# A change to a kernel

A Trainium2 kernel in raw Bass. Each change is traced through the code before it is run; then its result is given, and at the end why.

## The inputs

The reference program's inputs, by name, type and shape:

~~~text
x: float32 [32, 64, 256]
ctx_2048: float32 [32, 64, 256]
mask_1xSxS2_ff0: float32 [1, 64, 64]
L0_attn_Wq: float32 [256, 256]
L0_attn_Wk: float32 [256, 128]
L0_attn_Wv: float32 [256, 128]
L0_attn_Wo: float32 [256, 256]
L0_attn_lam_q1: float32 [8]
L0_attn_lam_k1: float32 [8]
L0_attn_lam_q2: float32 [8]
L0_attn_lam_k2: float32 [8]
L0_attn_g: float32 [16]
L0_xattn_W: float32 [64, 64]
L0_ffn_select_weight: float32 [8, 256, 8]
L0_ffn_select_mean_diff: float32 [8, 256]
L0_ffn_imp_center: float32 [8]
L0_ffn_imp_slope: float32 [8]
L0_ffn_lora_update: float32 [8, 256, 8]
L0_ffn_lora_degen: float32 [8, 256, 8]
L0_ffn_bias_w: float32 [8, 256]
L0_ffn_debias_w: float32 [8, 256]
L1_attn_A_log: float32 [32]
L1_attn_D: float32 [32]
L1_attn_B_w: float32 [64, 256]
L1_attn_B_b: float32 [64]
L1_attn_C_w: float32 [64, 256]
L1_attn_C_b: float32 [64]
L1_attn_dt_w: float32 [32, 256]
L1_attn_dt_b: float32 [32]
L1_attn_out_w: float32 [256, 256]
L1_attn_out_b: float32 [256]
L1_xattn_Wq: float32 [256, 2048]
L1_xattn_bq: float32 [2048]
L1_xattn_Wk: float32 [256, 512]
L1_xattn_bk: float32 [512]
L1_xattn_Wv: float32 [256, 512]
L1_xattn_bv: float32 [512]
L1_xattn_Wo: float32 [2048, 256]
L1_xattn_qn_w: float32 [128]
L1_xattn_kn_w: float32 [128]
L1_ffn_Wg: float32 [8, 256, 256]
L1_ffn_Wu: float32 [8, 256, 256]
L1_ffn_Wd: float32 [8, 256, 256]
L1_ffn_Ga: float32 [2, 256, 64]
L1_ffn_Gb: float32 [2, 64, 256]
L1_ffn_Ua: float32 [2, 256, 64]
L1_ffn_Ub: float32 [2, 64, 256]
L1_ffn_Da: float32 [2, 256, 64]
L1_ffn_Db: float32 [2, 64, 256]
L1_ffn_Wr: float32 [256, 8]
L1_ffn_temperature: float32 [1]
~~~

## The kernel

This version passes the check below. Parts that the changes do not touch are left out, as marked.

~~~python
import math
from contextlib import ExitStack
import numpy as np
import concourse.bass as bass
from concourse import mybir
F32 = mybir.dt.float32
F32R = mybir.dt.float32r
BF16 = mybir.dt.bfloat16
ALU = mybir.AluOpType
ACT = mybir.ActivationFunctionType
AX = mybir.AxisListType
P = 128
BATCH, SEQ, E = 32, 64, 256
TILES = BATCH * SEQ // P
# ... lines 15 to 20 left out
class Core:
    def __init__(self, nc, ctx, dram):
        self.nc, self.ctx, self.dram = nc, ctx, dram
        self.psum = ctx.enter_context(nc.psum_tensor("psum", [P, 8, 512], F32))
# ... lines 25 to 28 left out
    def sb(self, name, shape, dtype=F32):
        return self.ctx.enter_context(self.nc.sbuf_tensor(name, shape, dtype))
    def sem(self, name):
        self.semaphores.append(self.nc.alloc_semaphore(name=name))
        return self.semaphores[-1]
# ... lines 34 to 41 left out
def keep_clock(core, bank, count):
    for _ in range(count):
        core.nc.tensor.matmul(core.psum[:, bank, 0:P], core.ident[:], core.ident[:], start=True, stop=True)
class RowNorm:
    def __init__(self, core, stage, scope, count=TILES):
        nc = core.nc
        sb = lambda name, shape: scope.enter_context(nc.sbuf_tensor(f"{stage}_{name}", shape, F32))
        self.core, self.count = core, count
        self.sum2, self.half = sb("sum2", [P, count]), sb("half", [P, count])
# ... lines 51 to 79 left out
class FirstRows:
    PARTS = 4
    def __init__(self, core):
        self.core = core
        self.x_loaded = core.sems("x_loaded", self.PARTS)
        self.ident_loaded = core.sem("ident_loaded")
        self.stats_done = core.sem("first_stats_done")
    def groups(self):
        per = TILES // self.PARTS
        return [slice(g * per, (g + 1) * per) for g in range(self.PARTS)]
    def load(self, sp, g):
        core, tiles = self.core, self.groups()[g]
# ... lines 92 to 95 left out
        core, tiles = self.core, self.groups()[g]
# ... lines 97 to 100 left out
C_HEADS, C_HD = 8, 8
HALF_HEADS = C_HEADS // 2
PARTS = 3
K_TERMS = (0, 0, 0, 1, 1, 2)
TERMS = len(K_TERMS)
# ... lines 106 to 111 stand in the diff
def head_at(place):
    return place % LANES * HALF_HEADS + place // LANES
class FeatureStacks:
    def __init__(self, core, scope):
        sb = lambda name, shape, dt=F32: scope.enter_context(core.nc.sbuf_tensor(f"stacks_{name}", shape, dt))
# ... lines 117 to 122 stand in the diff
        to = self.dram[name].rearrange("(a d) g f -> a g d f", d=C_HD)[term, bass.ts(tile, 2 * C_HEADS)]
        return sp.dma_start(to, part)
    def load(self, sp, name, stack, tile, slot, done):
        of = self.dram[name][:, bass.ts(tile, 2 * C_HEADS), :].rearrange("p (b l h) f -> p b l (h f)", b=2, l=LANES)
        for lane in range(LANES):
            sp.dma_start(stack[LANE * lane:LANE * lane + MAX_ROW, slot].rearrange("p b h f -> p b (h f)"), of[:, :, lane]).then_inc(done, 16)
    def load_q(self, sp, tile, slot, done):
        of = self.dram["q_parts"][:, bass.ts(tile, 2 * C_HEADS), :].rearrange("p (b l h) f -> p b l (h f)", b=2, l=LANES)
        for lane in range(LANES):
            first = LANE * lane
            for a in range(PARTS):
# ... lines 134 to 139 stand in the diff
D_DV = 2 * D_HD
SWAP_HALVES = [lane ^ (D_HD // 2) for lane in range(32)]
LAMBDA_INIT = 0.8 - 0.6 * math.exp(-0.3 * 12)
RMS_EPS = 1e-6
def differential_attention(core, stacks):
    nc, dram, ps, ident = core.nc, core.dram, core.psum, core.ident
    with ExitStack() as scope:
        sb = lambda name, shape, dt=F32: scope.enter_context(nc.sbuf_tensor(f"da_{name}", shape, dt))
        sem = lambda name: core.sem(f"da_{name}")
# ... lines 149 to 175 left out
        first_ln = RowNorm(core, "first", scope, RING)
        context = sb("context", [P, TILES, E])
        k_parts, k_rest = sb("k_parts", [P, TILES, PARTS, E], BF16), sb("k_rest", [P, E])
# ... lines 179 to 185 left out
        scored, top_raw, top_ready, shifted, exp_done, probsT_psum, probsT_ready = (
            core.sems("da_" + n, 2) for n in ("scored", "top_raw", "top_ready", "shifted", "exp_done", "probsT_psum", "probsT_ready"))
# ... lines 188 to 192 left out
        ones_loaded, zeros_set, k_highs, k_step, k_split, k_stored = (
            sem(n) for n in ("ones_loaded", "zeros_set", "k_highs", "k_step", "k_split", "k_stored"))
        first_scaled, q_rows_ready, q_highs, q_step, q_split, q_stored, stacked = (
            sem(n) for n in ("first_scaled", "q_rows_ready", "q_highs", "q_step", "q_split", "q_stored", "stacked"))
# ... lines 197 to 202 stand in the diff
        def pipeline(eng, turn):
            first, last = 1, TILES - 3
            for t in range(-3, first):
                turn(t, lambda k: 0 <= k < TILES)
            with eng.Fori(first, NORM_TURN) as t:
                turn(t, lambda k: True)
            for t in range(NORM_TURN, last):
                turn(t, lambda k: True)
            for t in range(last, TILES + 1):
                turn(t, lambda k: 0 <= k < TILES)
        def started(t, first):
            return not isinstance(t, int) or t >= first
        def at(t, turn):
            return isinstance(t, int) and t == turn
        @block.sync
        def _(sp):
# ... lines 219 to 222 left out
            for g in range(1, first_rows.PARTS):
# ... lines 224 to 232 left out
            for lane in range(LANES):
                sp.dma_start(stacks.k_stack[LANE * lane + MAX_ROW:LANE * lane + STACK_ROWS].rearrange("p r b h f -> p (r b h f)"), dram["fa_ones"]).then_inc(ones_loaded, 16)
            def store_keys(n):
                sp.wait_ge(k_split, n + 1)
                for term, a in enumerate(K_TERMS):
                    stacks.store(sp, "k_parts", n, term, k_parts[:, n, a]).then_inc(k_stored, 16)
# ... lines 239 to 241 left out
            for n in range(RING):
                sp.wait_ge(q_split, n + 1)
                for a in range(PARTS):
                    stacks.store(sp, "q_parts", n, a, stacks.parts[:, n, a]).then_inc(q_stored, 16)
# ... lines 246 to 259 stand in the diff
            sp.wait_ge(first_rows.ident_loaded, 16)
        @block.gpsimd
        def _(pool):
# ... lines 263 to 268 left out
            nc.gpsimd.memset(stacks.zeros[:], 0.0).then_inc(zeros_set, 1)
            pool.wait_ge(zeros_set, 1)
            def split_keys(n):
# ... lines 272 to 274 left out
                nc.gpsimd.tensor_tensor(k_parts[:, n, 1], k_rest[:], stacks.zeros[:], ALU.add).then_inc(k_step, 1)
                pool.wait_ge(k_step, 2 * n + 2)
                nc.gpsimd.tensor_tensor(k_parts[:, n, 2], k_rest[:], k_parts[:, n, 1], ALU.subtract).then_inc(k_split, 1)
            def split_queries(n):
# ... lines 279 to 282 left out
                nc.gpsimd.tensor_tensor(q_rest[:], q_rows[:, n], stacks.parts[:, n, 0], ALU.subtract).then_inc(q_step, 1)
                pool.wait_ge(q_step, 2 * n + 1)
                nc.gpsimd.tensor_tensor(stacks.parts[:, n, 1], q_rest[:], stacks.zeros[:], ALU.add).then_inc(q_step, 1)
                pool.wait_ge(q_step, 2 * n + 2)
                nc.gpsimd.tensor_tensor(stacks.parts[:, n, 2], q_rest[:], stacks.parts[:, n, 1], ALU.subtract).then_inc(q_split, 1)
            def turn(t, valid):
                if valid(t):
# ... lines 290 to 295 left out
                    for half in range(2):
                        rows = slice(64 * half, 64 * half + 64)
# ... lines 298 to 307 left out
                for n in range(RING):
                    if at(t, NORM_TURN + 3 + n):
# ... lines 310 to 315 left out
        def _(act):
            act.preload_act_table_set(EXP_LN)
            lead_ln.on_scalar(act)
            def turn(t, valid):
# ... lines 320 to 325 left out
                if at(t, NORM_TURN + 1):
                    first_ln.on_scalar(act)
                for n in range(RING):
                    if at(t, NORM_TURN + 2 + n):
# ... lines 330 to 333 left out
                        nc.scalar.activation(stacks.parts[:, n, 0], core.x[:, n, :], ACT.Identity, **place).then_inc(q_highs, 1)
# ... lines 335 to 338 left out
                def exponentials(r):
                    act.wait_ge(shifted[r], t + 2)
                    nc.scalar.activation(probs[:, r], probs[:, r], ACT.Exp).then_inc(exp_done[r], 1)
                if at(t, 0):
# ... lines 343 to 375 left out
                if valid(t + 1):
                    if at(t, -1):
                        act.wait_ge(context_loaded[0], 16)
                    if at(t, 0):
# ... lines 380 to 382 left out
                if at(t, 0):
# ... lines 384 to 386 left out
        def _(dve):
# ... lines 388 to 391 left out
            dve.sem_inc(x_ready, 1)
# ... lines 393 to 400 left out
            def lambda_dots():
                dve.wait_ge(loaded, LOADS)
                nc.vector.tensor_tensor(lam_prod[:], lam_in[:, 0:2], lam_in[:, 2:4], ALU.mult).then_inc(lam_steps, 1)
                dve.wait_ge(lam_steps, 1)
# ... lines 405 to 410 stand in the diff
                dve.wait_ge(lam_steps, 2)
                nc.vector.tensor_scalar(minus_lam[:], lam[:], LAMBDA_INIT, -1.0, ALU.add, ALU.mult).then_inc(lam_ready, 1)
            def turn(t, valid):
                def maxima(r):
                    dve.wait_ge(scored[r], t + 2)
                    nc.vector.tensor_reduce(top[:, r], scores[r], AX.X, ALU.max).then_inc(top_raw[r], 1)
# ... lines 417 to 419 left out
                def shift(r):
# ... lines 421 to 423 left out
                    nc.vector.scalar_tensor_tensor(
                        probs[:, r].rearrange("p (h s) -> p h s", s=SEQ), scores[r], FLT_MAX,
                        top[:, r, :, None].to_broadcast([P, D_HEADS, SEQ]), ALU.min, ALU.subtract).then_inc(shifted[r], 1)
# ... lines 427 to 441 left out
                    nc.vector.stream_shuffle(rot_c[:], rot_b[:], SWAP_HALVES).then_inc(rot_swaps, 1)
                if valid(t + 1):
                    shift(0)
# ... lines 445 to 450 stand in the diff
                if valid(t + 2):
                    dve.wait_ge(rot_parts, t + 3)
                    dve.wait_ge(rot_swaps, t + 3)
                    nc.vector.tensor_tensor(rot[:], rot_a[:], rot_c[:], ALU.add).then_inc(rot_ready, 1)
                if valid(t - 1):
# ... lines 456 to 461 stand in the diff
                    dve.wait_ge(heads_rows, t + 1)
                    nc.vector.reciprocal(inv[:].rearrange("p r (g h) -> p r g h", h=2), sums).then_inc(inv_ready, 1)
# ... lines 464 to 475 left out
                if at(t, NORM_TURN):
                    dve.wait_ge(stats_done, RING)
                    first_ln.on_vector(dve)
                if at(t, NORM_TURN + 1):
# ... lines 480 to 485 left out
                if at(t, -1):
                    ln.on_vector(dve)
                if at(t, 0):
# ... lines 489 to 491 left out
                    lambda_dots()
                if isinstance(t, int) and t == -1:
# ... lines 494 to 502 stand in the diff
                    for half, bank in enumerate(banks):
                        rows = slice(64 * half, 64 * half + 64)
                        nc.tensor.matmul(ps[:, bank, :], causal_rows[rows], causal[rows], start=True, stop=False, skip_group_check=True)
                    for b in range(2):
                        for half, bank in enumerate(banks):
                            rows = slice(64 * half, 64 * half + 64)
                            done = nc.tensor.matmul(
                                ps[64 * b:64 * b + 64, bank, :], rot[rows, r * P + 64 * b:r * P + 64 * b + 64],
# ... lines 511 to 520 left out
                if valid(t + 1):
# ... lines 522 to 524 left out
                    if started(t, 0):
                        pe.wait_ge(shifted[0], t + 1)
# ... lines 527 to 531 left out
                        pe.wait_ge(parts_ready, t)
                    turn_probs(0)
                if valid(t + 1):
# ... lines 535 to 540 stand in the diff
                    pe.wait_ge(xn_ready, t + 4)
                    if valid(t + 2):
                        pe.wait_ge(v_kept, t + 3)
                    if valid(t + 1):
                        pe.wait_ge(shifted[0], t + 2)
# ... lines 546 to 548 left out
                if valid(t):
# ... lines 550 to 552 left out
                    for c in range(2):
# ... lines 554 to 556 left out
                        for b in range(2):
                            for j in range(4 * c, 4 * c + 4):
                                weights = probsT[:].rearrange("p r (j t) -> p r j t", t=P)[:, :, j, 64 * b:64 * b + 64]
# ... lines 560 to 567 stand in the diff
                        pe.wait_ge(shifted[0], t + 2)
                    else:
                        pe.wait_ge(x_ready, t)
# ... lines 571 to 576 stand in the diff
                        for r in range(2):
                            for g in range(2 * c, 2 * c + 2):
# ... lines 579 to 584 stand in the diff
                        done = nc.tensor.matmul(ps[:, 2, E:2 * E], attnT[:, c * P:(c + 1) * P], w_o[:, c],
                                                start=(c == 0), stop=(c == KC - 1))
                    done.then_inc(out_psum, 1)
                if valid(t + 3):
                    pe.wait_ge(xT_ready, t + 4)
                    if at(t, -3):
                        pe.wait_ge(projection_loaded, 32)
                    if at(t, -2):
# ... lines 593 to 607 left out
def feature_attention(core, stacks):
    nc, dram, ps, ident = core.nc, core.dram, core.psum, core.ident
    with ExitStack() as scope:
        sb = lambda name, shape, dt=F32: scope.enter_context(nc.sbuf_tensor(f"fa_{name}", shape, dt))
        sem = lambda name: core.sem(f"fa_{name}")
        ln = RowNorm(core, "fa", scope)
        ident_bf = sb("ident_bf", [P, P], BF16)
        w_out = sb("w_out", [P, P])
        rows = sb("rows", [P, E])
        zeros, parts, q_stack, k_stack = stacks.zeros, stacks.parts, stacks.q_stack, stacks.k_stack
# ... lines 618 to 624 stand in the diff
        probs = sb("probs", [P, 4, 2, 2, E])
        mixedT = sb("mixedT", [P, 2, E])
        inv = sb("inv", [P, 2 * C_HEADS])
        mixed = sb("mixed", [P, 2, 2, C_HEADS * C_HD])
# ... lines 629 to 634 left out
        stored, stacked, max_stacked = core.sems("fa_stored", RING), core.sems("fa_stacked", RING), core.sems("fa_max_stacked", 2)
        values_psum, values_ready, max_scored, max_taken = (sem(n) for n in ("values_psum", "values_ready", "max_scored", "max_taken"))
# ... lines 637 to 643 left out
        LOADS, STORES = (LANES + LANES * PARTS) * 16, PARTS * 16
        block = scope.enter_context(nc.Block())
        def pipeline(eng, turn):
            first, last = RING + 1, TILES - 3
            exists = lambda k: 0 <= k < TILES
            for t in range(-1, first):
                turn(t, lambda d: (t + d) % RING, lambda d: (t + d) // RING, exists)
            with eng.Fori(0, (last - first) // RING) as i:
                for r in range(RING):
                    turn(RING * i + (first + r), lambda d: (first + r + d) % RING, lambda d: i + (first + r + d) // RING, lambda k: True)
            for t in range(last, TILES + 1):
                turn(t, lambda d: (t + d) % RING, lambda d: (t + d) // RING, exists)
        assert (TILES - 3 - 1) % RING == 0
        def started(t, first):
            return not isinstance(t, int) or t >= first
        @block.sync
        def _(sp):
            sp.dma_start(ident_bf[:], dram["ident_bf"]).then_inc(loaded, 16)
            sp.dma_start(w_out[:], dram["fa_w_out"]).then_inc(loaded, 16)
            def load_context(tile, slot):
                sp.dma_start(context[:, slot], dram["ctx"][bass.ts(tile, P), :]).then_inc(context_ready[slot], 16)
            for tile in range(RING - 2):
                load_context(tile, tile)
            def max_to_stack(tile, slot, b):
                sp.wait_ge(max_rows_ready, 2 * tile + (b + 1))
                for lane in range(LANES):
                    sp.dma_start(q_stack[LANE * lane + MAX_ROW:LANE * lane + STACK_ROWS, slot, b],
                                 max_rows[PARTS * HALF_HEADS * lane:PARTS * HALF_HEADS * (lane + 1), b]).then_inc(max_stacked[b], 16)
            def load(t, slot, round):
                sp.wait_ge(scored, 8 * (t - 1))
                stacks.load_k(sp, t + 2, slot, stacked[slot])
                sp.wait_ge(stored[slot], STORES * round)
                stacks.load_q(sp, t + 2, slot, stacked[slot])
            def store(t, slot):
                sp.wait_ge(split_done, t + 1)
                for a in range(PARTS):
                    stacks.store(sp, "q_parts", t + 3, a, parts[:, slot, a]).then_inc(stored[slot], 16)
            def turn(t, ring, rounds, valid):
                if valid(t + 3):
                    if started(t, 1):
                        sp.wait_ge(values_psum, t)
                    load_context(t + 3, ring(3))
                if valid(t):
                    max_to_stack(t, ring(0), 1)
                if valid(t + 2) and started(t, 2):
                    load(t, ring(2), rounds(2))
                if valid(t + 1):
                    max_to_stack(t + 1, ring(1), 0)
                if valid(t + 3) and started(t, 1):
                    store(t, ring(3))
            pipeline(sp, turn)
# ... lines 695 to 704 stand in the diff
            def divide(tile, b):
                count = 2 * tile + (b + 1)
                dve.wait_ge(mixed_rows, count)
# ... lines 708 to 711 left out
                nc.vector.tensor_tensor(out, view[:, :, 0:C_HD].rearrange("p (q h) d -> p q h d", q=2),
                                        inv[:].rearrange("p (q h) -> p q h", q=2)[:, :, :, None].to_broadcast([P, 2, C_HEADS, C_HD]),
                                        ALU.mult).then_inc(mixed_ready, 1)
            def turn(t, ring, rounds, valid):
# ... lines 716 to 739 left out
        def _(act):
            def values_of(tile, slot):
                act.wait_ge(values_psum, tile + 1)
                nc.scalar.copy(values[:, slot, :, :, 0:C_HD],
                               ps[:, 7, 0:E].rearrange("p (k g d) -> p k g d", k=2, d=C_HD)).then_inc(values_ready, 1)
            def max_to_rows(tile, b):
                act.wait_ge(max_turned, 2 * tile + (b + 1))
                nc.scalar.copy(max_rows[0:PARTS * C_HEADS, b], ps[0:PARTS * C_HEADS, 7, 0:E]).then_inc(max_rows_ready, 1)
# ... lines 748 to 755 left out
            def turn(t, ring, rounds, valid):
# ... lines 757 to 789 left out
                if valid(t + 1):
                    if isinstance(t, int) and t == -1:
                        act.wait_ge(cleared_values, 2)
                    values_of(t + 1, ring(1))
# ... lines 794 to 799 left out
        def _(pool):
# ... lines 801 to 805 left out
            by_lane = lambda a: a.rearrange("p q (r c) -> p q r c", r=LANES)
            few_zeros = by_lane(zeros[:, 0:2 * C_HEADS].rearrange("p (q h) -> p q h", q=2))
            def split(n, slot, round):
                pool.wait_ge(rows_ready, n - 3)
                if started(n, 2 * RING):
                    pool.wait_ge(stored[slot], STORES * round - STORES)
                pool.wait_ge(split_done, n - 3)
                nc.gpsimd.tensor_tensor(parts[:, slot, 0], rows[:], zeros[:], ALU.add).then_inc(high_ready, 1)
                pool.wait_ge(high_ready, n - 3)
                nc.gpsimd.tensor_tensor(rest[:], rows[:], parts[:, slot, 0], ALU.subtract).then_inc(split_step, 1)
                pool.wait_ge(split_step, 2 * n - 7)
                nc.gpsimd.tensor_tensor(parts[:, slot, 1], rest[:], zeros[:], ALU.add).then_inc(split_step, 1)
                pool.wait_ge(split_step, 2 * n - 6)
                nc.gpsimd.tensor_tensor(parts[:, slot, 2], rest[:], parts[:, slot, 1], ALU.subtract).then_inc(split_done, 1)
            def split_max(tile, b):
                count = 2 * tile + (b + 1)
                pool.wait_ge(max_taken, 16 * tile + (8 * b + 8))
                nc.gpsimd.tensor_tensor(max_parts[:, b, :, :, 0], by_lane(neg_max[:, b]), few_zeros, ALU.add).then_inc(max_high, 1)
                pool.wait_ge(max_high, count)
                nc.gpsimd.tensor_tensor(by_lane(max_rest[:, b]), by_lane(neg_max[:, b]), max_parts[:, b, :, :, 0], ALU.subtract).then_inc(max_left, 1)
# ... lines 826 to 829 left out
            def turn(t, ring, rounds, valid):
                if valid(t + 3) and started(t, 1):
                    split(t + 3, ring(3), rounds(3))
                if isinstance(t, int) and t == -1:
                    pool.sem_inc(split_done, 1)
# ... lines 835 to 845 left out
                    nc.gpsimd.tensor_tensor(core.x[:, t - 1, :], core.x[:, t - 1, :], selu[:], ALU.add).then_inc(x_ready, 1)
                if valid(t + 1):
                    split_max(t + 1, 1)
# ... lines 849 to 858 stand in the diff
                                        q_stack[lane, slot, b, h // LANES, :], start=True, stop=True)
            def mix(tile, slot, b, half):
                pe.wait_ge(exp_done, 8 * tile + (4 * b + 2 * half + 2))
# ... lines 862 to 865 left out
                for k in range(2):
                    for c in range(4):
                        h = 4 * half + c
                        done = nc.tensor.matmul(ps[32 * c:32 * c + 32, 6, half * E:(half + 1) * E], values[:, slot, k, 8 * b + head_at(h), :],
# ... lines 870 to 878 left out
            def turn_max(tile, b):
                pe.wait_ge(max_split, 2 * tile + (b + 1))
                for q in range(2):
                    done = nc.tensor.matmul(ps[0:PARTS * C_HEADS, 7, q * P:(q + 1) * P],
                                            max_parts[:, b, q].rearrange("p r a h -> p (r a h)"), ident_bf[:], start=True, stop=True)
                done.then_inc(max_turned, 1)
            def turn(t, ring, rounds, valid):
# ... lines 886 to 907 stand in the diff
                heads(0, 0)
                if valid(t - 1):
                    mix(t - 1, ring(-1), 1, 1)
# ... lines 911 to 927 left out
                if valid(t):
                    mix(t, ring(0), 0, 0)
# ... lines 930 to 934 left out
                if valid(t):
                    mix(t, ring(0), 0, 1)
# ... lines 937 to 947 left out
                if valid(t + 1):
                    pe.wait_ge(context_ready[ring(1)], 16 * rounds(1) + 16)
                    pe.wait_ge(max_rows_ready, 2 * t + 3)
                    for k in range(2):
                        done = nc.tensor.transpose(ps[:, 7, k * P:(k + 1) * P], context[:, ring(1), k * P:(k + 1) * P], ident[:])
                    done.then_inc(values_psum, 1)
                heads(1, 3)
                if valid(t):
                    mix(t, ring(0), 1, 0)
# ... lines 957 to 959 left out
F_N, F_S, F_H = 8, 8, 8
# ... lines 961 to 968 left out
LEVELS = SEQ.bit_length() - 1
# ... lines 970 to 972 left out
class GroupNorm(RowNorm):
# ... lines 974 to 977 left out
    def moments_of(self, dve, g):
        nc, of = self.core.nc, slice(g * S_GROUP, (g + 1) * S_GROUP)
# ... lines 980 to 988 left out
    def rstd_of(self, act, g):
        nc, of = self.core.nc, slice(g * S_GROUP, (g + 1) * S_GROUP)
# ... lines 991 to 999 left out
def selected_state_space(core, staged, w_q_high, w_q_low):
    nc, dram, ps, ident = core.nc, core.dram, core.psum, core.ident
    with ExitStack() as scope:
        sb = lambda name, shape, dt=F32: scope.enter_context(nc.sbuf_tensor(f"fs_{name}", shape, dt))
        sem = lambda name: core.sem(f"fs_{name}")
# ... lines 1005 to 1008 left out
        center, slope, first = sb("center", [P, F_N]), sb("slope", [P, F_N]), sb("first", [P, F_N])
# ... lines 1010 to 1058 left out
        XT_BANK, F_BANK, DT_BANK, BACK_BANK, SPANS_BANK, TURNED_BANK, SCORES_BANK, SHIFT_BANK = 0, 2, 3, 4, 4, 6, 6, 7
        of_group = lambda g: slice(g * S_GROUP, (g + 1) * S_GROUP)
# ... lines 1061 to 1067 left out
        def pipeline(eng, turn, before):
            first = 3
            rounds = (TILES - before - first) // 2
            exists = lambda k: 0 <= k < TILES
            for t in range(-before, first):
                turn(t, lambda d: (t + d) % 2, exists)
            with eng.Fori(0, rounds) as i:
                for r in range(2):
                    turn(2 * i + (first + r), lambda d: (first + r + d) % 2, lambda k: True)
            for t in range(first + 2 * rounds, TILES + 1):
                turn(t, lambda d: (t + d) % 2, exists)
        def started(t, first):
            return not isinstance(t, int) or t >= first
        block = scope.enter_context(nc.Block())
        @block.sync
        def _(sp):
            for out, src in ((w_in[:], chunked(dram["ff_w_in"])), (debias[:], chunked(dram["ff_debias"])), (w_back[0:F_ROWS], dram["ff_w_back"]),
                             (center[:], dram["ff_center"]), (slope[:], dram["ff_slope"]), (first[:], dram["ff_first"])):
# ... lines 1086 to 1098 left out
        def _(pool):
            nc.gpsimd.memset(chosen[:], 0.0).then_inc(zeroed, 1)
            pool.wait_ge(zeroed, 1)
            def choose(g):
# ... lines 1103 to 1105 left out
                local = slice(g % 2 * S_GROUP, (g % 2 + 1) * S_GROUP)
# ... lines 1107 to 1116 left out
            def split_queries(first, last):
                for k in range(first, last):
                    columns = slice(k * Q_PIECE, (k + 1) * Q_PIECE)
# ... lines 1120 to 1150 left out
        def _(act):
# ... lines 1152 to 1195 left out
            def decays(g):
                act.wait_ge(spans_psum, g + 1)
                for k in range(2):
                    levels = slice(k * LEVELS // 2, (k + 1) * LEVELS // 2)
# ... lines 1200 to 1202 left out
            def query_highs(first, last):
                for k in range(first, last):
                    columns = slice(2 * k * Q_PIECE, 2 * (k + 1) * Q_PIECE)
# ... lines 1206 to 1264 left out
        def _(dve):
# ... lines 1266 to 1277 left out
            def shifted(g):
                if g == 0:
                    dve.wait_ge(shift_ready, 1)
                for k in range(2):
                    dve.wait_ge(f_projected, 2 * g + k + 1)
                    pair = slice(g * S_GROUP + 2 * k, g * S_GROUP + 2 * k + 2)
# ... lines 1284 to 1289 left out
            def gates(h):
                of = slice(h * HALF, (h + 1) * HALF)
# ... lines 1292 to 1300 left out
                nc.vector.tensor_reduce(raw[:], squares.rearrange("p t (n s) -> p t n s", s=F_S), AX.X, ALU.add).then_inc(gate_step, 1)
# ... lines 1302 to 1314 left out
                nc.vector.tensor_reduce(best[:, of], gate[:], AX.X, ALU.max).then_inc(gate_step, 1)
# ... lines 1316 to 1319 left out
                nc.vector.tensor_tensor(gate[:], gate[:], every(first), ALU.mult).then_inc(gate_step, 1)
                nc.vector.tensor_tensor(keep[:, of], keep[:, of], lnf.rstd[:, of], ALU.mult).then_inc(gate_step, 1)
                dve.wait_ge(gate_step, base + 13)
                nc.vector.tensor_reduce(pick[:, of], gate[:], AX.X, ALU.max).then_inc(gate_step, 1)
# ... lines 1324 to 1332 left out
            def update(g):
                for t in tiles_of(g):
                    dve.wait_ge(back, 2 * g + t % S_GROUP // 2 + 1)
                    at = t % 2 * E
                    nc.vector.scalar_tensor_tensor(core.x[:, t, :], core.x[:, t, :], keep[:, t:t + 1], ps[:, BACK_BANK + t % S_GROUP // 2, at:at + E],
# ... lines 1338 to 1360 left out
            def own_terms(g):
# ... lines 1362 to 1364 left out
                nc.vector.tensor_reduce(same_dot[:, of_group(g)], same[:], AX.X, ALU.add).then_inc(own_step, 1)
# ... lines 1366 to 1395 left out
            lnf.offset_of(slice(0, TILES)).then_inc(lnf.offsets, 1)
# ... lines 1397 to 1399 left out
            shifted(0)
            shifted(1)
            gates(0)
            shifted(2)
            shifted(3)
# ... lines 1405 to 1457 left out
        def _(pe):
# ... lines 1459 to 1477 left out
            def project_update(g):
                pe.wait_ge(xT_ready, KC * (g + 1))
                for k in range(2):
                    if g >= 2:
                        pe.wait_ge(proj_ready, 2 * (g - 2) + k + 1)
                    for at in range(2):
                        u = 2 * k + at
                        for c in range(KC):
                            done = nc.tensor.matmul(ps[:, update_bank(g) + k, at * F_IN:(at + 1) * F_IN], xT[:, g % 2, c, u * P:(u + 1) * P], w_in[:, c],
# ... lines 1487 to 1495 left out
            def back_rows(g):
# ... lines 1497 to 1499 left out
                for k in range(2):
                    if g >= 1:
                        pe.wait_ge(x_moved, S_GROUP * (g - 1) + 2 * (k + 1))
                    for at in range(2):
                        u = 2 * k + at
                        done = nc.tensor.matmul(ps[:, BACK_BANK + k, at * E:(at + 1) * E], chosenT[:, g % 2, u * P:(u + 1) * P], w_back[0:F_ROWS],
# ... lines 1506 to 1523 left out
            def score(g):
# ... lines 1525 to 1529 left out
                for u in range(S_GROUP):
                    tokens = slice(u * P, (u + 1) * P)
                    done = nc.tensor.matmul(ps[:, SCORES_BANK, tokens], b_rows[:, g % 2, tokens], c_rows[:, g % 2, tokens], start=True, stop=True)
                done.then_inc(scored, 1)
            def span(g):
# ... lines 1535 to 1539 left out
                for m in range(LEVELS):
                    k, at = SPANS_BANK + m // (LEVELS // 2), m % (LEVELS // 2)
# ... lines 1542 to 1617 left out
G_HEADS, G_KV, G_HD = 16, 4, 128
# ... lines 1619 to 1623 left out
        done = nc.tensor.matmul(out, lhsT[i], rhs[j], start=start and k == 0, stop=stop and k == 2)
    return done
def grouped_attention(core, raw, w_q_high, w_q_low):
    nc, dram, ps, ident = core.nc, core.dram, core.psum, core.ident
    with ExitStack() as scope:
        sb = lambda name, shape, dt=F32: scope.enter_context(nc.sbuf_tensor(f"ga_{name}", shape, dt))
        sem = lambda name: core.sem(f"ga_{name}")
# ... lines 1631 to 1664 left out
        scored, scoresT_ready, turned, masked, top_ready, shifted, exp_done, totals, inv_ready, probs_ready = (
            sem(n) for n in ("scored", "scoresT_ready", "turned", "masked", "top_ready", "shifted", "exp_done", "totals", "inv_ready", "probs_ready"))
# ... lines 1667 to 1671 left out
        def mixed_of(j):
            bank = 6 if j < 2 else 4
# ... lines 1674 to 1678 left out
        def pipeline(eng, turn):
            first, last = 1, TILES - 2
# ... lines 1681 to 1708 left out
        def _(pool):
# ... lines 1710 to 1717 left out
            def turn(t, valid):
# ... lines 1719 to 1730 left out
                if valid(t):
                    pool.wait_ge(top_ready, t + 1)
                    nc.gpsimd.tensor_tensor(probs[:], probs[:], top[:, :, None].to_broadcast([P, G_HEADS, SEQ]), ALU.subtract).then_inc(shifted, 1)
# ... lines 1734 to 1749 left out
        def _(act):
# ... lines 1751 to 1771 left out
            def turn(t, valid):
# ... lines 1773 to 1812 left out
                if valid(t):
                    act.wait_ge(shifted, t + 1)
# ... lines 1815 to 1840 left out
        def _(dve):
# ... lines 1842 to 1844 left out
            dve.sem_inc(x_ready, 1)
# ... lines 1846 to 1850 left out
            def query_sums(n, half):
                columns = slice(HALF * G_HD * half, HALF * G_HD * (half + 1))
                dve.wait_ge(squares_ready, 4 * n + (2 * half + 2))
                nc.vector.tensor_reduce(q_sum[:, HALF * half:HALF * (half + 1)], q_scaled[:, columns].rearrange("p (h d) -> p h d", d=G_HD),
                                        AX.X, ALU.add).then_inc(q_sums, 1)
            def key_steps(n):
# ... lines 1857 to 1859 left out
                nc.vector.tensor_reduce(k_sum[:], k_squares[:].rearrange("p (j d) -> p j d", d=G_HD), AX.X, ALU.add).then_inc(k_sums, 1)
# ... lines 1861 to 1866 left out
            def mask_scores(t, bank):
# ... lines 1868 to 1871 left out
                nc.vector.tensor_reduce(top[:], probs[:], AX.X, ALU.max).then_inc(top_ready, 1)
# ... lines 1873 to 1877 left out
            def turn(t, valid):
# ... lines 1879 to 1910 left out
                if valid(t):
                    dve.wait_ge(exp_done, t + 1)
                    nc.vector.tensor_reduce(total[:], probs[:], AX.X, ALU.add).then_inc(totals, 1)
# ... lines 1914 to 1939 left out
        def _(pe):
# ... lines 1941 to 1948 left out
            def mix(n, pair):
                bank = 4 if pair else 6
                for j in (2 * pair, 2 * pair + 1):
                    of, columns, at = slice(j * G_HD, (j + 1) * G_HD), slice(j * E, (j + 1) * E), slice((j % 2) * E, (j % 2 + 1) * E)
# ... lines 1953 to 2072 left out
M_EXPERTS, M_FF = 8, 256
# ... lines 2074 to 2078 left out
def mixture(core):
    nc, dram, ps, ident = core.nc, core.dram, core.psum, core.ident
    with ExitStack() as scope:
        sb = lambda name, shape, dt=F32: scope.enter_context(nc.sbuf_tensor(f"mo_{name}", shape, dt))
        sem = lambda name: core.sem(f"mo_{name}")
        ln = RowNorm(core, "mo", scope)
        RAW, RING, LAG, MATRICES = 2, 2, 2, 3
# ... lines 2086 to 2091 left out
        temperature, first = sb("temperature", [P, 1]), sb("first", [P, M_EXPERTS])
# ... lines 2093 to 2238 left out
        def _(dve):
# ... lines 2240 to 2253 left out
            def route(part):
# ... lines 2255 to 2274 left out
                if part == 2:
# ... lines 2276 to 2279 left out
                    nc.vector.tensor_reduce(total[:], zone[:], AX.X, ALU.add).then_inc(route_step, 1)
# ... lines 2281 to 2284 left out
                    nc.vector.tensor_reduce(best[:], near[:], AX.X, ALU.max).then_inc(route_step, 1)
# ... lines 2286 to 2288 left out
                    nc.vector.tensor_tensor(rank[:], rank[:], every(first), ALU.mult).then_inc(route_step, 1)
                    dve.wait_ge(route_step, 12)
                    nc.vector.tensor_reduce(best[:], rank[:], AX.X, ALU.max).then_inc(route_step, 1)
                if part == 3:
# ... lines 2293 to 2297 left out
                    nc.vector.tensor_reduce(best[:], gate[:], AX.X, ALU.max).then_inc(route_step, 1)
# ... lines 2299 to 2301 left out
                    nc.vector.tensor_tensor(rank[:], rank[:], every(first), ALU.mult).then_inc(route_step, 1)
                    dve.wait_ge(route_step, 18)
                    nc.vector.tensor_reduce(best[:], rank[:], AX.X, ALU.max).then_inc(route_step, 1)
                    dve.wait_ge(route_step, 19)
                    nc.vector.tensor_tensor(hot2[:], rank[:], across(best), ALU.is_equal).then_inc(route_step, 1)
                if part == 4:
# ... lines 2308 to 2312 left out
                    nc.vector.tensor_reduce(best[:], near[:], AX.X, ALU.add).then_inc(route_step, 1)
# ... lines 2314 to 2321 left out
                if part == 5:
# ... lines 2323 to 2329 left out
                    nc.vector.tensor_reduce(total[:], zone[:], AX.X, ALU.add).then_inc(route_step, 1)
# ... lines 2331 to 2496 left out
def decoder(nc, dram):
    with ExitStack() as ctx:
        for name, count in (("q_parts", PARTS), ("k_parts", TERMS)):
            dram[name] = nc.dram_tensor(name, (count * C_HD, BATCH * C_HEADS, E), BF16, kind="Internal").ap()
        core = Core(nc, ctx, dram)
        with ExitStack() as scope:
            stacks = FeatureStacks(core, scope)
# ... lines 2504 to 2565 left out
        half = 1 << level
# ... lines 2567 to 2595 left out
~~~

## The check

Each version is built for the chip and then run in the instruction-level simulator with its race detector on. The run must end, and the outputs must be finite and agree with the reference within bounds. A version can fail by a data race, a semaphore race, a deadlock, NaN or inf, wrong values, a read of memory that it has not written, or a refusal by the build. The simulator fills memory that was never written with NaN and refuses most reads of bytes that still belong to an earlier tile.

## Change 1, to the kernel above

~~~diff
--- before.py
+++ after.py
@@ -106,6 +106,7 @@
 MAX_ROW = TERMS * C_HD
 STACK_ROWS = MAX_ROW + PARTS
 LANES, LANE = 2, 64
+EARLY_MAXIMA = 10
 RING = 4
 V_COLS = 32
 SELU_SCALE, SELU_ALPHA = 1.0507009873554805, 1.6732632423543772
@@ -117,6 +118,7 @@
         self.dram = core.dram
         self.zeros = sb("zeros", [P, E])
         self.parts = sb("parts", [P, RING, PARTS, E], BF16)
+        self.neg_max = sb("neg_max", [P, 2, 2, C_HEADS])
         self.q_stack = sb("q_stack", [P, RING, 2, HALF_HEADS, E], BF16)
         self.k_stack = sb("k_stack", [P, RING, 2, HALF_HEADS, E], BF16)
     def store(self, sp, name, tile, term, part):
@@ -134,6 +136,13 @@
                 count = (PARTS - a) * C_HD
                 sp.dma_start(self.q_stack[first:first + count, slot].rearrange("p b h f -> p b (h f)"), of[0:count, :, lane]).then_inc(done, 16)
                 first += count
+    def largest(self, core, bank, slot, b, h, q):
+        lane = slice(LANE * (h % LANES), LANE * (h % LANES) + MAX_ROW)
+        return core.nc.tensor.matmul(core.psum[:, bank, q * E:(q + 1) * E], self.q_stack[lane, slot, b, h // LANES, q * P:(q + 1) * P],
+                                     self.k_stack[lane, slot, b, h // LANES, :], start=True, stop=True)
+    def take_maximum(self, core, bank, b, h):
+        return core.nc.vector.tensor_reduce(self.neg_max[:, b, :, head_at(h)], core.psum[:, bank, :].rearrange("p (q k) -> p q k", q=2),
+                                            AX.X, ALU.max, negate=True)
     def load_k(self, sp, tile, slot, done):
         self.load(sp, "k_parts", self.k_stack, tile, slot, done)
 D_HEADS, D_KV_HEADS, D_HD = 16, 8, 8
@@ -197,6 +206,7 @@
         projection_loaded, ln_offset_ready = sem("projection_loaded"), sem("ln_offset_ready")
         rot_products, rot_swaps = sem("rot_products"), sem("rot_swaps")
         first_offset = sem("first_offset")
+        first_stacked, early_scored, early_taken = sem("first_stacked"), sem("early_scored"), sem("early_taken")
         LOADS = 7 * 16
         NORM_TURN = 5
         block = scope.enter_context(nc.Block())
@@ -246,14 +256,15 @@
             sp.wait_ge(k_stored, 16 * TERMS * STORED)
             for n in range(RING):
                 sp.wait_ge(q_stored, 16 * PARTS * RING)
-                stacks.load_q(sp, n, n, stacked)
-                stacks.load_k(sp, n, n, stacked)
+                stacks.load_q(sp, n, n, stacked if n else first_stacked)
+                stacks.load_k(sp, n, n, stacked if n else first_stacked)
             for n in range(STORED, TILES):
                 store_keys(n)
             for group in context_loaded:
                 sp.wait_ge(group, 16)
             sp.wait_ge(projection_loaded, 32)
-            sp.wait_ge(stacked, 16 * (LANES + LANES * PARTS) * RING)
+            sp.wait_ge(first_stacked, 16 * (LANES + LANES * PARTS))
+            sp.wait_ge(stacked, 16 * (LANES + LANES * PARTS) * (RING - 1))
             sp.wait_ge(k_stored, 16 * TERMS * TILES)
             sp.wait_ge(ones_loaded, 16 * LANES)
             sp.wait_ge(loaded, LOADS)
@@ -405,6 +416,10 @@
                 nc.vector.tensor_reduce(lam_dot[:], lam_prod[:], AX.X, ALU.add).then_inc(lam_dots, 1)
                 for c in range(KC):
                     nc.vector.tensor_scalar(w_o[:, c], w_o[:, c], gain[:], 1.0 - LAMBDA_INIT, ALU.mult, ALU.mult).then_inc(wo_scaled, 1)
+            def early_maxima(first, last):
+                for n in range(first, last):
+                    dve.wait_ge(early_scored, n + 1)
+                    stacks.take_maximum(core, 4 + n % 2, n // C_HEADS, n % C_HEADS).then_inc(early_taken, 1)
             def lambda_difference():
                 dve.wait_ge(lam_exps, 1)
                 nc.vector.tensor_tensor(lam[:], lam_exp[:, 0:1], lam_exp[:, 1:2], ALU.subtract).then_inc(lam_steps, 1)
@@ -445,6 +460,10 @@
                 if valid(t - 1):
                     dve.wait_ge(squares_ready, t)
                     nc.vector.tensor_reduce(square_sum[:], by_head(squares[:]), AX.X, ALU.add).then_inc(square_sums, 1)
+                if at(t, TILES - 1):
+                    early_maxima(0, 3)
+                if at(t, TILES):
+                    early_maxima(6, 7)
                 if valid(t + 1):
                     maxima(1)
                     bound(1)
@@ -456,6 +475,10 @@
                     dve.wait_ge(rms_ready, t)
                     nc.vector.tensor_tensor(by_head(scaled[:]), by_head(attn[:]), rms_inv[:, :, None].to_broadcast([P, D_HEADS, D_DV]),
                                             ALU.mult).then_inc(scaled_ready, 1)
+                if at(t, TILES - 1):
+                    early_maxima(3, 6)
+                if at(t, TILES):
+                    early_maxima(7, EARLY_MAXIMA)
                 if valid(t + 1):
                     shift(1)
                 if valid(t):
@@ -494,9 +517,21 @@
                     lambda_difference()
             pipeline(dve, turn)
             dve.wait_ge(stats_done, TILES)
+            dve.wait_ge(early_taken, EARLY_MAXIMA)
         @block.tensor
         def _(pe):
             pe.wait_ge(first_rows.ident_loaded, 16)
+            def early_scores(first, last):
+                if first == 0:
+                    pe.wait_ge(first_stacked, 16 * (LANES + LANES * PARTS))
+                    pe.wait_ge(shifted[1], TILES)
+                    pe.wait_ge(ones_loaded, 16 * LANES)
+                for n in range(first, last):
+                    if n >= 2:
+                        pe.wait_ge(early_taken, n - 1)
+                    for q in range(2):
+                        done = stacks.largest(core, 4 + n % 2, 0, n // C_HEADS, n % C_HEADS, q)
+                    done.then_inc(early_scored, 1)
             def turn(t, valid):
                 def score(r):
                     banks = (2 + 2 * r, 3 + 2 * r)
@@ -535,6 +570,8 @@
                     if started(t, 0):
                         pe.wait_ge(shifted[1], t + 1)
                     score(1)
+                if at(t, TILES - 1):
+                    early_scores(0, 2)
                 if valid(t):
                     turn_probs(1)
                 if valid(t + 3):
@@ -560,8 +597,11 @@
                                 out = ps[64 * (j % 2):64 * (j % 2) + 64, c, :].rearrange("p (g r b t) -> p g r b t", g=2, r=2, b=2)[:, (j // 2) % 2, :, b, :]
                                 done = nc.tensor.matmul(out, values[:, b, j, :], weights, start=True, stop=True)
                         done.then_inc(heads_psum, 1)
+                if at(t, TILES - 1):
+                    early_scores(2, 4)
                 if valid(t - 1):
                     if at(t, TILES):
+                        early_scores(6, 8)
                         keep_clock(core, 3, 10)
                     pe.wait_ge(scaled_ready, t)
                     if valid(t + 1):
@@ -571,6 +611,8 @@
                     for c in range(KC):
                         done = nc.tensor.transpose(ps[:, 2, c * P:(c + 1) * P], scaled[:, c * P:(c + 1) * P], ident[:])
                     done.then_inc(attnT_psum, 1)
+                if at(t, TILES):
+                    early_scores(8, EARLY_MAXIMA)
                 if valid(t):
                     for c in range(2):
                         pe.wait_ge(headsT_ready, 2 * t + (c + 1))
@@ -579,6 +621,8 @@
                                 done = nc.tensor.transpose(ps[:, 6 + r, g * P:(g + 1) * P],
                                                            headsT[:].rearrange("p (g r t) -> p g r t", g=4, r=2)[:, g, r, :], ident[:])
                     done.then_inc(heads_rows, 1)
+                if at(t, TILES - 1):
+                    early_scores(4, 6)
                 if valid(t - 1):
                     pe.wait_ge(attnT_ready, t)
                     for c in range(KC):
@@ -618,7 +662,7 @@
         context = sb("context", [P, RING, E])
         rest = sb("rest", [P, E])
         values = sb("values", [P, RING, 2, 2 * C_HEADS, V_COLS])
-        neg_max = sb("neg_max", [P, 2, 2, C_HEADS])
+        neg_max = stacks.neg_max
         max_rest = sb("max_rest", [P, 2, 2, C_HEADS])
         max_parts = sb("max_parts", [P, 2, 2, LANES, PARTS, HALF_HEADS], BF16)
         max_rows = sb("max_rows", [P, 2, E], BF16)
@@ -695,10 +739,12 @@
         @block.vector
         def _(dve):
             nc.vector.memset(slope[:], SELU_SCALE * SELU_ALPHA).then_inc(consts_set, 1)
+            dve.sem_inc(max_taken, EARLY_MAXIMA)
             def maximum(tile, b, h):
+                if isinstance(tile, int) and 16 * tile + 8 * b + h < EARLY_MAXIMA:
+                    return
                 dve.wait_ge(max_scored, 16 * tile + (8 * b + h + 1))
-                nc.vector.tensor_reduce(neg_max[:, b, :, head_at(h)], ps[:, h % 2, :].rearrange("p (q k) -> p q k", q=2),
-                                        AX.X, ALU.max, negate=True).then_inc(max_taken, 1)
+                stacks.take_maximum(core, h % 2, b, h).then_inc(max_taken, 1)
             def row_stats(tile):
                 dve.wait_ge(x_ready, tile + 1)
                 nc.vector.bn_stats(core.row_stats[:, tile, :], core.x[:, tile, :]).then_inc(stats_done, 1)
@@ -849,10 +895,7 @@
             pipeline(pool, turn)
         @block.tensor
         def _(pe):
-            def largest(slot, b, h, q):
-                lane = slice(LANE * (h % LANES), LANE * (h % LANES) + MAX_ROW)
-                return nc.tensor.matmul(ps[:, h % 2, q * E:(q + 1) * E], q_stack[lane, slot, b, h // LANES, q * P:(q + 1) * P],
-                                        k_stack[lane, slot, b, h // LANES, :], start=True, stop=True)
+            pe.sem_inc(max_scored, EARLY_MAXIMA)
             def score(slot, b, h, k):
                 lane = slice(LANE * (h % LANES), LANE * (h % LANES) + STACK_ROWS)
                 return nc.tensor.matmul(ps[:, 2 + h % 4, k * E:(k + 1) * E], k_stack[lane, slot, b, h // LANES, k * P:(k + 1) * P],
@@ -886,22 +929,22 @@
                 def heads(b, g):
                     for r in range(LANES):
                         h, beside = 2 * g + r, 2 * g + 1 - r
-                        if valid(t + 1):
+                        early = isinstance(t, int) and 16 * (t + 1) + 8 * b + h < EARLY_MAXIMA
+                        if valid(t + 1) and not early:
                             if (b, h) == (0, 0) and started(t + 1, RING):
                                 pe.wait_ge(stacked[ring(1)], LOADS * rounds(1))
-                            if not isinstance(t, int) or 8 * b + h >= 2 or t + 1:
-                                pe.wait_ge(max_taken, 16 * (t + 1) + (8 * b + h - 1))
+                            pe.wait_ge(max_taken, 16 * (t + 1) + (8 * b + h - 1))
                         if valid(t) and r == 0:
                             if g == 0:
                                 pe.wait_ge(max_stacked[b], 16 * LANES * (t + 1))
                             if not isinstance(t, int) or 8 * t + 4 * b + g >= 2:
                                 pe.wait_ge(exp_done, 8 * t + (4 * b + g - 1))
                         for half in range(2):
-                            if valid(t + 1):
-                                taken = largest(ring(1), b, h, half)
+                            if valid(t + 1) and not early:
+                                taken = stacks.largest(core, h % 2, ring(1), b, h, half)
                             if valid(t):
                                 done = score(ring(0), b, beside, half)
-                        if valid(t + 1):
+                        if valid(t + 1) and not early:
                             taken.then_inc(max_scored, 1)
                     if valid(t):
                         done.then_inc(scored, 1)
~~~

### Trace

1. The hunks, in order.
- `EARLY_MAXIMA = 10` is added.
- `neg_max` [P,2,2,8] F32 (128 B per partition) moves into `FeatureStacks`.
- `largest` and `take_maximum` become methods with the bank as an argument.
- Three semaphores appear: `first_stacked`, `early_scored`, `early_taken`.
- SP counts slot 0's stack loads on `first_stacked` and slots 1 to 3 on `stacked`, with both tail waits changed.
- DVE gets `early_maxima` for n = 0..9 over banks 4 and 5, in turns 15 and 16, plus a tail wait.
- PE gets `early_scores` in five pieces over the same banks.
- `feature_attention` aliases `neg_max`, pre-increments `max_taken` and `max_scored` by 10, and skips maxima 0..9 of tile 0 on DVE and PE.

2. Load counts. TILES = 32*64/128 = 16. `load_q` issues LANES*PARTS = 6 DMAs and `load_k` issues 2, so slot 0 gives 8*16 = 128. PE and SP wait for `16 * (LANES + LANES * PARTS)` = 128, the full total. The other slots give 3*128 = 384, matching `(RING - 1)`. The Trainium skill ("DMA: Bandwidth & Descriptors") warns that only the full count means that the data landed. Both waits are full totals, so no partial count can pass.

3. Are all rows of the early operands written? `largest` reads rows 0..47 and 64..111 (MAX_ROW = 6*8 = 48). `load_q` writes 24+16+8 = 48 rows per lane, and `load_k` writes 48. Rows 48..50 are not read by `largest`. The slot is 0, b is `n // C_HEADS`, and h//LANES is 0..3. Everything read is covered by `first_stacked`.

4. Are banks 4 and 5 free? `score(1)` uses `(2 + 2 * r, 3 + 2 * r)` = 4,5. Its last call is turn 14, and its reader `shift(1)` brings `shifted[1]` to 14+2 = 16. PE waits `shifted[1], TILES` = 16 before n = 0. Could `turn_probs` also use 4 or 5? Its body is left out. For r = 1 it follows `score(1)` in the same turn, while banks 4,5 hold unread scores. For r = 0, `score(1)` follows with only `shifted[1], t + 1` between, which would overwrite an unread transpose. Neither fits the working loop. The other printed uses in turns 15 and 16 are heads 0,1, attnT 2, output 2, rows 6,7 and `keep_clock(core, 3, 10)`. No printed line conflicts.

5. Bank reuse. n writes bank 4+n%2 after `early_taken, n - 1`; that count includes the maximum of n-2, the last reader. The increment follows both q halves, and DVE waits `early_scored, n + 1`. For n = 2 the wait is 1, and for n = 9 it is 8. While DVE reads bank 4, PE writes bank 5. No collision arises. Each output half is 256 columns with start=True and nothing accumulates, so clearing bits in the bank loses no data.

6. Turn 15, does the interleaving deadlock? PE: scores 0,1 need no `early_taken`; then come `turn_probs(1)`, the heads matmuls, and scores 2,3, which need taken 1,2. DVE: square reduction of tile 14, then maxima 0,1,2, where 2 waits for score 2, after the heads. Could the heads need a DVE copy placed later? The DVE lines from `shift(0)` to the reciprocal are contiguous apart from the printed rotation block. A probsT copy on DVE would therefore stand before maxima 0, or after the `heads_rows` wait. The latter would already be a cycle, because heads precede `heads_rows`. No cycle follows for score 2.

7. Does DVE's `squares_ready, 15` depend on PE work behind score 2? In the old order `scaled_ready, 15` came before `heads_rows` on PE, so squares cannot need anything after `attnT_psum`. The only new gate between is scores 2,3, needing maxima 0,1, which stand behind `squares_ready`. PE issues `heads_psum` before that gate, so even a squares instruction queued behind a headsT copy is reached.

8. Next, DVE does the scaling and then maxima 3,4,5. Maxima 4 and 5 wait for scores after `heads_rows`. PE needs `scaled_ready` 15, issued before them, then `headsT_ready`. Could that copy be on DVE? Before `shift(0)` it would wait on heads, which in steady turns stand behind `shifted[0], t + 2`: already a cycle. After the `heads_rows` wait it is also a cycle. So it is not on DVE. Score 4 needs taken 3 (maximum 2, done), and score 5 needs 4 (maximum 3). Then `heads_rows` reaches 16 for DVE, and attnT can finish. This closes.

9. Turn 16. PE scores 6,7 need taken 5,6, both from turn 15. DVE: square reduction, maximum 6, scaling, maxima 7,8,9. PE's `scaled_ready, 16` needs only maximum 6, already scored. Scores 8,9 need taken 7,8, that is maxima 6,7, and 7 was scored. `headsT_ready` is not waited here. Calls cover 0-2, 2-4, 4-6, 6-8, 8-10 on PE and 0-3, 3-6, 6-7, 7-10 on DVE. Each covers 0..9 once. The last pipeline range runs 13..16 as integers, so `at` fires.

10. Does SP reach slot 0's loads without turn-15 results? `q_split` comes from the Pool turns 8..11. The key splits before STORED are in left-out code; only keys below STORED precede the loads, the rest follow in `range(STORED, TILES)`. The value of STORED and its turn are not printed. Key n is split by about turn n, so a cycle would need the last turns' keys in the first group, which the split in two argues against.

11. Handover. Maxima 0..9 write `neg_max[:, 0, :, all heads]` and `neg_max[:, 1, :, head_at(0)]`, `head_at(1)`. DVE ends with `early_taken, 10`, so all writes complete before its block ends. `early_scored` 10 was waited by DVE, and `first_stacked` by PE and SP. Nothing increments afterwards.

12. Feature phase counts. `max_taken` starts with +10. Pool's `split_max(0,0)` waits for 8 and reads finished data; `split_max(0,1)` waits for 16, needing six real maxima. PE's n = 10 waits for 9 and n = 12 for 11, which means that maximum 10 was taken. Tile 1 h = 0 waits for 15 (maximum 14). DVE n = 10 waits `max_scored` 11 = 10 + the first matmul. The constant increment precedes each engine's real ones, so no wait is met by the wrong increment. Is +10 legal for a sequencer increment? Printed code only uses 1. The Trainium skill overview says that compute semaphores go by 1; a `sem_inc` is not attached to an engine instruction, and it does not say more.

13. Skips agree: `early` is 16*(t+1)+8b+h < 10, true only at t = -1, for b=0 all h and b=1 h=0,1, equal to DVE's test. The dropped special case covered tile 0 heads 0,1, now early. `taken` is assigned before its guarded increment. With `valid(t)` false, `done` is not used.

14. Earlier start of `turn_max(0,0)`: it reads `ident_bf`, and the wait on `loaded` is in left-out lines. Its former delay was a chain through `max_split`, which carries no load order, so an explicit wait must exist elsewhere. Overwriting `neg_max` by tile 1 keeps whatever guard stood outside `maximum`, whose body was printed whole.

15. Forecast: no fault is found. The riskiest access is the early matmul into banks 4,5, closed by `pe.wait_ge(shifted[1], TILES)` and `early_taken, n - 1`. Residual doubt lies with the increment of 10, the three extra semaphores and the left-out lines.

Verdict before the run: it passes the check (chance of passing: 80 in 100).

### Result

The version passed the check.

## Why change 1 passed

A near version failed with a semaphore race:

~~~text
SemaphoreRace: PE (I-2827) waits for semaphore $181 da_stacked >= 128, which can be met by SP (I-150) (incremented it to 16), SP (I-151) (incremented it to 32), SP (I-152) (incremented it to 48), SP (I-153) (incremented it to 64), SP (I-154) (incremented it to 80), SP (I-155) (incremented it to 96), SP (I-156) (incremented it to 112), SP (I-157) (incremented it to 128) and also by SP (I-177) (incremented it to 400), SP (I-178) (incremented it to 416), SP (I-179) (incremented it to 432), SP (I-180) (incremented it to 448), SP (I-181) (incremented it to 464), SP (I-182) (incremented it to 480), SP (I-183) (incremented it to 496), SP (I-184) (incremented it to 512): on hardware the wait may pas [cut]
~~~

From that version to this one:

~~~diff
--- before.py
+++ after.py
@@ -207,5 +207,5 @@
         rot_products, rot_swaps = sem("rot_products"), sem("rot_swaps")
         first_offset = sem("first_offset")
-        early_scored, early_taken = sem("early_scored"), sem("early_taken")
+        first_stacked, early_scored, early_taken = sem("first_stacked"), sem("early_scored"), sem("early_taken")
         LOADS = 7 * 16
         NORM_TURN = 5
@@ -257,6 +257,6 @@
             for n in range(RING):
                 sp.wait_ge(q_stored, 16 * PARTS * RING)
-                stacks.load_q(sp, n, n, stacked)
-                stacks.load_k(sp, n, n, stacked)
+                stacks.load_q(sp, n, n, stacked if n else first_stacked)
+                stacks.load_k(sp, n, n, stacked if n else first_stacked)
             for n in range(STORED, TILES):
                 store_keys(n)
@@ -264,5 +264,6 @@
                 sp.wait_ge(group, 16)
             sp.wait_ge(projection_loaded, 32)
-            sp.wait_ge(stacked, 16 * (LANES + LANES * PARTS) * RING)
+            sp.wait_ge(first_stacked, 16 * (LANES + LANES * PARTS))
+            sp.wait_ge(stacked, 16 * (LANES + LANES * PARTS) * (RING - 1))
             sp.wait_ge(k_stored, 16 * TERMS * TILES)
             sp.wait_ge(ones_loaded, 16 * LANES)
@@ -523,5 +524,5 @@
             def early_scores(first, last):
                 if first == 0:
-                    pe.wait_ge(stacked, 16 * (LANES + LANES * PARTS))
+                    pe.wait_ge(first_stacked, 16 * (LANES + LANES * PARTS))
                     pe.wait_ge(shifted[1], TILES)
                     pe.wait_ge(ones_loaded, 16 * LANES)
~~~

The easiest place to break was PE's early read of slot 0 in `q_stack` and `k_stack`. `load_q` issues six DMAs and `load_k` two, so slot 0 adds 8*16 = 128. The line that keeps the read ordered is `pe.wait_ge(first_stacked, 16 * (LANES + LANES * PARTS))`. Only slot 0's eight loads increment that semaphore (`stacked if n else first_stacked`), so 128 is its full total.

The near version waited for 128 on `stacked`, which all four slots increment to 512. Its message says that `da_stacked >= 128` can be met by SP (I-150) to (I-157), which reach 128 and so are slot 0's loads, and also by SP (I-177) to (I-184), which raise it from 384 to 512 and so are slot 3's. SP issues the slots without waiting between them for their completion. The Trainium skill's DMA page says that completion is not FIFO and that two in-flight DMAs on one semaphore can let a wait pass before the first has landed. The deciding rule comes from the message and that page. SP's tail waits now use 128 on `first_stacked` and 128*3 = 384 on `stacked`, again full totals. What the near version does on a chip was not run.

The trace in hindsight. Step 2 decided it: it counted 8*16 = 128 for slot 0 and 384 for the rest, and closed both waits as full totals. It did not spell out that 128 on a semaphore shared by four slots would be a race. Step 4 on banks 4 and 5, steps 6 to 8 on the copies, step 10 on STORED and step 14 on the wait for `ident_bf` rested on left-out lines. The pass settles for the simulator the doubts about `sem_inc` by 10, the number of semaphores, deadlock and the banks. None of this was run on a chip.

To carry over. When a change adds an earlier wait for the first of several DMA groups that are in flight together, check that each increment of its semaphore that the wait does not count is ordered after the wait or after the increments that it counts, as when only that group increments the semaphore and the count is its full total, and that the later waits are recounted.
